# A change to a kernel

A Trainium2 kernel in Tile for eight cores. Each change is traced through the code before it is run; then its result is given, and at the end why.

## The inputs

From the reference program:

~~~python
kernel_name = 'mk_adaln_d2_jaxref_r8_a4f2d6'
~~~

The reference program's inputs, by name, type and shape, before any split over the cores:

~~~text
L0_attn_q: bfloat16 [8, 512, 128]
L0_attn_wq: bfloat16 [128, 128]
L0_attn_wk: bfloat16 [128, 128]
L0_attn_wv: bfloat16 [128, 128]
L0_attn_wo: bfloat16 [128, 128]
L0_ffn_uzman_embeddings: bfloat16 [8, 128]
L0_ffn_W1: bfloat16 [8, 128, 512]
L0_ffn_b1: bfloat16 [8, 512]
L0_ffn_W2: bfloat16 [8, 512, 128]
L0_ffn_b2: bfloat16 [8, 128]
L0_ffn_onbellek_durumu: bfloat16 [8]
L0_c: bfloat16 [8, 128]
L0_wmod: bfloat16 [128, 768]
L1_attn_W_qkv: bfloat16 [384, 128]
L1_ffn_W1: bfloat16 [8, 128, 512]
L1_ffn_b1: bfloat16 [8, 512]
L1_ffn_W2: bfloat16 [8, 512, 128]
L1_ffn_b2: bfloat16 [8, 128]
L1_ffn_Wr: bfloat16 [128, 8]
L1_ffn_br: bfloat16 [8]
L1_c: bfloat16 [8, 128]
L1_wmod: bfloat16 [128, 768]
~~~

## The kernel

This version passes the check below.

~~~python
import concourse.bass as bass
import concourse.tile as tile
from concourse import mybir
from concourse.masks import make_identity
F32 = mybir.dt.float32
BF = mybir.dt.bfloat16
FR = mybir.dt.float32r
AF = mybir.ActivationFunctionType
OP = mybir.AluOpType
AX = mybir.AxisListType
ALL = ("core_a", "core_b", "hbm")
BIG = 1.0e30
def input_shard_spec():
    return {
        "L0_attn_q": (ALL, None, None),
        "L0_c": (ALL, None),
        "L1_c": (ALL, None),
    }
def kernel(tc, ins, outs):
    nc = tc.nc
    V, S, G, T = nc.vector, nc.scalar, nc.gpsimd, nc.tensor
    with (
        tc.sbuf_pool(name="const", bufs=1) as cp,
        tc.sbuf_pool(name="work", bufs=2) as wp,
        tc.sbuf_pool(name="att", bufs=4) as ap,
        tc.sbuf_pool(name="hid", bufs=4) as hp,
        tc.psum_pool(name="pbig", bufs=4) as pbig,
        tc.psum_pool(name="pmid", bufs=2) as pmid,
        tc.psum_pool(name="psml", bufs=2) as psml,
    ):
        def big(shape, dt=F32):
            return pbig.tile(shape, dt, tag="b", name="pb_")
        def mid(shape, dt=F32):
            return pmid.tile(shape, dt, tag="b", name="pm_")
        def sml(shape, dt=F32):
            return psml.tile(shape, dt, tag="b", name="ps_")
        every = cp.tile([128, 2, 8, 256], BF, name="every")
        mine = cp.tile([128, 2, 256], BF, name="mine")
        with tc.manual_schedule():
            cT = cp.tile([128, 2], BF, name="cT")
            for l in range(2):
                S.dma_start(out=cT[:, l:l + 1], in_=ins[f"L{l}_c"][:, :].rearrange("a k -> k a"))
            x0 = cp.tile([128, 4, 128], BF, name="x0")
            nc.sync.dma_start(out=x0[:], in_=ins["L0_attn_q"][0].rearrange("(p j) d -> p j d", j=4))
            wmod = []
            for l in range(2):
                wmod.append(cp.tile([128, 768], BF, name=f"wmod{l}"))
            nc.sync.dma_start(out=wmod[0][:], in_=ins["L0_wmod"][:, :])
            wA = cp.tile([128, 4, 128], BF, name="wA")
            for i, n in enumerate(["wq", "wk", "wv", "wo"]):
                nc.sync.dma_start(out=wA[:, i, :], in_=ins["L0_attn_" + n][:, :])
            W1, W2 = [], []
            for l in range(2):
                W1.append(cp.tile([128, 8, 512], BF, name=f"W1_{l}"))
                W2.append(cp.tile([128, 8, 4, 128], BF, name=f"W2_{l}"))
            def load_w(l, hh):
                es = slice(4 * hh, 4 * hh + 4)
                nc.sync.dma_start(out=W2[l][:, es], in_=ins[f"L{l}_ffn_W2"][es].rearrange("e (p c) d -> p e c d", c=4))
                nc.sync.dma_start(out=W1[l][:, es, :], in_=ins[f"L{l}_ffn_W1"][es].rearrange("e d h -> d e h"))
            b1sb, b2sb = [], []
            for l in range(2):
                b1sb.append(cp.tile([8, 512], BF, name=f"b1sb{l}"))
                b2sb.append(cp.tile([8, 128], BF, name=f"b2sb{l}"))
            emb = cp.tile([8, 128], BF, name="emb")
            onb = cp.tile([128, 8], BF, name="onb")
            brb = cp.tile([128, 8], BF, name="brb")
            wr = cp.tile([128, 8], BF, name="wr")
            wB = cp.tile([128, 3, 128], BF, name="wB")
            load_w(0, 0)
            nc.sync.dma_start(out=wmod[1][:], in_=ins["L1_wmod"][:, :])
            nc.sync.dma_start(out=emb[:], in_=ins["L0_ffn_uzman_embeddings"][:, :])
            nc.sync.dma_start(out=b1sb[0][:], in_=ins["L0_ffn_b1"][:, :])
            nc.sync.dma_start(out=b2sb[0][:], in_=ins["L0_ffn_b2"][:, :])
            nc.sync.dma_start(out=onb[:], in_=ins["L0_ffn_onbellek_durumu"][:].unsqueeze(0).to_broadcast([128, 8]))
            load_w(0, 1)
            nc.sync.dma_start(out=wB[:], in_=ins["L1_attn_W_qkv"].rearrange("(i e) d -> e i d", i=3))
            nc.sync.dma_start(out=b1sb[1][:], in_=ins["L1_ffn_b1"][:, :])
            nc.sync.dma_start(out=b2sb[1][:], in_=ins["L1_ffn_b2"][:, :])
            nc.sync.dma_start(out=brb[:], in_=ins["L1_ffn_br"][:].unsqueeze(0).to_broadcast([128, 8]))
            nc.sync.dma_start(out=wr[:], in_=ins["L1_ffn_Wr"][:, :])
            load_w(1, 0)
            load_w(1, 1)
            eps = cp.tile([128, 1], F32, name="eps")
            V.memset(eps[:], 1e-5)
            dum = cp.tile([128, 1], F32, name="dum")
            S.preload_act_table_set("natural_log_exp_and_others")
            onesb = cp.tile([128, 128], BF, name="onesb")
            V.memset(onesb[:], 1.0)
            onesr = cp.tile([128, 128], FR, name="onesr")
            V.tensor_copy(onesr[:], onesb[:])
            mhalf = cp.tile([128, 4], F32, name="mhalf")
            V.memset(mhalf[:], -0.5)
            half = cp.tile([128, 4], F32, name="half")
            V.memset(half[:], 0.5)
            idf = cp.tile([128, 128], F32, name="idf")
            make_identity(nc, idf[:])
            idb = cp.tile([128, 128], BF, name="idb")
            V.tensor_copy(idb[:], idf[:])
            e1 = cp.tile([128, 2], F32, name="e1m")
            S.activation(e1[:], cT[:], AF.Exp, scale=-1.0)
            G.tensor_scalar(e1[:], e1[:], 1.0, None, OP.add)
            sf = cp.tile([128, 2], F32, name="sf")
            V.reciprocal(e1[:], e1[:])
            G.tensor_tensor(sf[:], cT[:], e1[:], OP.mult)
            sl = cp.tile([128, 2, 2], BF, name="sl")
            G.tensor_copy(sl[:, :, 0], sf[:])
            G.tensor_tensor(sl[:, :, 1], sf[:], sl[:, :, 0], OP.subtract)
            mod = [None, None]
            def modulation(l):
                pm = sml([128, 6, 2])
                for i in range(6):
                    T.matmul(pm[:, i, :], wmod[l][:, i * 128:(i + 1) * 128], sl[:, l, :], start=True, stop=True)
                m = cp.tile([128, 6], F32, name=f"mod{l}")
                V.tensor_reduce(m[:], pm[:], AX.X, OP.add)
                V.tensor_scalar(m[:, 1:6:3], m[:, 1:6:3], 1.0, None, OP.add)
                s2 = cp.tile([128, 2], F32, name=f"s2_{l}")
                gab = cp.tile([128, 2], F32, name=f"gab_{l}")
                g = m[:, 2:6:3]
                V.tensor_scalar(s2[:], g, 0.0, -0.5, OP.is_ge, OP.add)
                V.scalar_tensor_tensor(gab[:], g, -1.0, g, OP.mult, OP.max)
                V.tensor_scalar(gab[:], gab[:], 2.0, 0.5, OP.mult, OP.max)
                V.tensor_tensor(gab[:], gab[:], s2[:], OP.mult)
                mod[l] = (m, gab)
            def stats(x, mv, j):
                st = ap.tile([128, 6], F32, name="st")
                V.bn_stats(st[:], x[:, j, :])
                V.bn_aggr(mv[:, j, :], st[:])
            def rstd_act(mv, rs, js):
                lnv = wp.tile([128, 4], F32, name="lnv")
                S.activation(lnv[:, js], mv[:, js, 1], AF.Ln, bias=eps[:])
                S.activation(rs[:, js], lnv[:, js], AF.Exp, scale=-0.5)
            def rstd_pool(mv, rs, js):
                G.tensor_scalar(rs[:, js], mv[:, js, 1], 1e-5, None, OP.add)
                G.tensor_tensor(rs[:, js], rs[:, js], mhalf[:, js], OP.pow)
            def xnorm_v(xn, x, mv, rs, j):
                V.tensor_scalar(xn[:, j, :], x[:, j, :], mv[:, j, 0:1], rs[:, j:j + 1], OP.subtract, OP.mult)
            def xnorm_s(xn, x, rs, nmr, j):
                S.activation(xn[:, j, :], x[:, j, :], AF.Identity, bias=nmr[:, j:j + 1], scale=rs[:, j:j + 1])
            def nmr_(mv, rs, nmr, js):
                V.scalar_tensor_tensor(nmr[:, js], mv[:, js, 0], -1.0, rs[:, js], OP.mult, OP.mult)
            def lnset(nm):
                return (wp.tile([128, 4, 2], F32, name=nm + "mv"), wp.tile([128, 4], F32, name=nm + "rs"),
                        wp.tile([128, 4], F32, name=nm + "nmr"))
            def prep_b1(l):
                pb = sml([128, 4, 8], BF)
                for c in range(4):
                    T.transpose(pb[:, c, :], b1sb[l][:].rearrange("e (p c) -> e c p", c=4)[:, c, :], idb[0:8, 0:8])
                t = cp.tile([128, 4, 8], F32, name=f"b1T{l}")
                V.tensor_copy(t[:], pb[:])
                return t
            def prep_gb(l):
                dg = cp.tile([128, 128], FR, name=f"dg{l}")
                V.tensor_scalar(dg[:], idf[:], mod[l][1][:, 1:2], None, OP.mult)
                pg = sml([128, 128])
                T.matmul(pg[:], onesr[:], dg[:], start=True, stop=True)
                gbb = cp.tile([128, 128], BF, name=f"gbb{l}")
                V.tensor_copy(gbb[:], pg[:])
                b2g = cp.tile([8, 128], F32 if l else FR, name=f"b2g{l}")
                V.tensor_tensor(b2g[:], b2sb[l][:], pg[0:8, :], OP.mult)
                W2g = cp.tile([128, 8, 4, 128], BF, name=f"W2g{l}")
                for e in range(8):
                    G.tensor_tensor(W2g[:, e], W2[l][:, e], gbb[:].unsqueeze(1).to_broadcast([128, 4, 128]), OP.mult)
                return b2g, W2g
            mv, rs, nmr = lnset("a0")
            for j in range(4):
                stats(x0, mv, j)
            rstd_act(mv, rs, slice(0, 4))
            modulation(0)
            nmr_(mv, rs, nmr, slice(0, 4))
            xn = wp.tile([128, 4, 128], F32, name="xnf")
            for j in (2, 3):
                xnorm_s(xn, x0, rs, nmr, j)
            for j in (0, 1):
                xnorm_v(xn, x0, mv, rs, j)
            m0, gab0 = mod[0]
            pa = sml([128, 128])
            T.matmul(pa[:], wA[:, 0, :], wA[:, 1, :], start=True, stop=True)
            A0 = cp.tile([128, 128], FR, name="A0")
            S.activation(A0[:], pa[:], AF.Copy, scale=8.0 ** -0.5)
            pv = mid([128, 128], BF)
            T.transpose(pv[:], wA[:, 2, :], idb[:])
            wvT0 = cp.tile([128, 128], FR, name="wvT0")
            S.copy(wvT0[:], pv[:])
            pt = sml([128, 4, 128])
            for j in range(4):
                T.transpose(pt[:, j, :], xn[:, j, :], idf[:])
            hT = wp.tile([128, 512], FR, name="hT0")
            hTv = hT[:].rearrange("d (p j) -> d p j", j=4)
            src = pt[:].rearrange("d j p -> d p j")
            V.tensor_scalar(hTv[:, 0:64, :], src[:, 0:64, :], m0[:, 1:2], m0[:, 0:1], OP.mult, OP.add)
            S.activation(hTv[:, 64:128, :], src[:, 64:128, :], AF.Identity, bias=m0[:, 0:1], scale=m0[:, 1:2])
            pg = mid([128, 512])
            for q in range(2):
                T.matmul(pg[:, 256 * q:256 * q + 256], A0[:], hT[:, 256 * q:256 * q + 256], start=True, stop=True)
            GT = wp.tile([128, 512], FR, name="GT0")
            S.copy(GT[:, 0:256], pg[:, 0:256])
            V.tensor_copy(GT[:, 256:512], pg[:, 256:512])
            pS = []
            def score0(i):
                t = big([128, 512])
                T.matmul(t[:], GT[:, 128 * i:128 * i + 128], hT[:], start=True, stop=True)
                pS.append(t)
            score0(0)
            score0(1)
            pv = sml([128, 4, 128])
            for k in range(4):
                T.matmul(pv[:, k, :], hT[:, k * 128:(k + 1) * 128], wvT0[:], start=True, stop=True)
            score0(2)
            wog = cp.tile([128, 128], F32, name="wog")
            V.tensor_scalar(wog[:], wA[:, 3, :], gab0[:, 0:1], None, OP.mult)
            pw = sml([128, 128])
            T.transpose(pw[:], wog[:], idf[:])
            V0 = wp.tile([128, 4, 128], FR, name="V0")
            S.copy(V0[:], pv[:])
            woT = cp.tile([128, 128], F32, name="woT")
            S.copy(woT[:], pw[:])
            P = [None] * 4
            wj = [None] * 4
            Z = [None] * 4
            def soft0(i):
                nm = ap.tile([128, 1], F32, name="nm")
                V.tensor_reduce(nm[:], pS[i][:], AX.X, OP.max, negate=True)
                P[i] = ap.tile([128, 512], FR, name="P0")
                sm = ap.tile([128, 1], F32, name="sm")
                S.activation(P[i][:], pS[i][:], AF.Exp, bias=nm[:], accum_out=sm[:])
                return sm
            def wscale(i, sm):
                rc = ap.tile([128, 1], F32, name="rc")
                V.reciprocal(rc[:], sm[:])
                wj[i] = ap.tile([128, 128], FR, name="wj")
                V.tensor_scalar(wj[i][:], woT[:], rc[:], None, OP.mult)
            def zmat(i, eng):
                pz = mid([128, 4, 128])
                for k in range(4):
                    T.matmul(pz[:, k, :], P[i][:, k * 128:(k + 1) * 128], wj[i][:], start=True, stop=True)
                return pz
            Zt = [wp.tile([128, 4, 2, 128], FR, name="Z") for _ in range(2)]
            def zev(i, pz, eng):
                dst = Zt[i // 2][:, :, i % 2, :]
                if eng == "s":
                    S.copy(dst, pz[:])
                else:
                    V.tensor_copy(dst, pz[:])
            x1 = wp.tile([128, 4, 128], F32, name="x1")
            mvb, rsb, nmrb = lnset("b0")
            def ymat(h):
                py = sml([128, 2, 128])
                for k in range(4):
                    T.matmul(py[:], V0[:, k, :], Zt[h][:, k], start=(k == 0), stop=(k == 3))
                return py
            def x1make(h, py):
                for jj in range(2):
                    j = 2 * h + jj
                    V.tensor_tensor(x1[:, j, :], py[:, jj, :], x0[:, j, :], OP.add)
                    stats(x1, mvb, j)
            b1T = [prep_b1(0), None]
            b2g0, W2g0 = prep_gb(0)
            W2g = [W2g0, None]
            embf = cp.tile([8, 2, 128], F32, name="embf")
            G.tensor_copy(embf[:, 0, :], emb[:])
            esq = cp.tile([8, 128], F32, name="esq")
            en = cp.tile([8, 1], F32, name="en")
            G.tensor_tensor(esq[:], embf[:, 0, :], embf[:, 0, :], OP.mult)
            V.tensor_reduce(en[:], esq[:], AX.X, OP.add)
            G.tensor_tensor(en[:], en[:], half[0:8, 0:1], OP.pow)
            G.tensor_scalar(en[:], en[:], 1e-8, None, OP.add)
            V.reciprocal(en[:], en[:])
            V.tensor_scalar(embf[:, 1, :], embf[:, 0, :], en[:], None, OP.mult)
            pe = sml([128, 2, 8])
            for k in range(2):
                T.transpose(pe[:, k, :], embf[:, k, :], idf[0:8, 0:8])
            rw0 = cp.tile([128, 16], F32, name="rw0")
            V.tensor_copy(rw0[:], pe[:].rearrange("p a b -> p (a b)"))
            onb01 = cp.tile([128, 8], F32, name="onb01")
            V.tensor_scalar(onb01[:], onb[:], 0.1, None, OP.mult)
            s0 = soft0(0)
            s1 = soft0(1)
            wscale(0, s0)
            z0 = zmat(0, None)
            score0(3)
            wscale(1, s1)
            z1 = zmat(1, None)
            s2 = soft0(2)
            zev(0, z0, "s")
            zev(1, z1, "s")
            s3 = soft0(3)
            wscale(2, s2)
            z2 = zmat(2, None)
            wscale(3, s3)
            y0 = ymat(0)
            z3 = zmat(3, None)
            zev(2, z2, "s")
            x1make(0, y0)
            zev(3, z3, "s")
            lo, hi = slice(0, 2), slice(2, 4)
            rstd_act(mvb, rsb, lo)
            y1 = ymat(1)
            S.preload_act_table_set("gelu_and_others")
            xnb = wp.tile([128, 4, 128], F32, name="xnf")
            nmr_(mvb, rsb, nmrb, lo)
            xnorm_s(xnb, x1, rsb, nmrb, 0)
            xnorm_v(xnb, x1, mvb, rsb, 1)
            def moe_T(l, xn, h, hT, hF, engs):
                m = mod[l][0]
                pt = sml([128, 2, 128])
                for jj in range(2):
                    T.transpose(pt[:, jj, :], xn[:, 2 * h + jj, :], idf[:])
                src = pt[:].rearrange("d j p -> d (j p)")
                c = slice(256 * h, 256 * h + 256)
                V.tensor_scalar(hT[:, c], src, m[:, 4:5], m[:, 3:4], OP.mult, OP.add)
                S.activation(hF[:, c], src, AF.Identity, bias=m[:, 3:4], scale=m[:, 4:5])
            def up(l, e, hid, hT, h, plan):
                if h is None:
                    for c in range(4):
                        ph = big([128, 512])
                        T.matmul(ph[:], W1[l][:, e].rearrange("d (p c) -> d c p", c=4)[:, c, :], hT[:], start=True, stop=True)
                        act(l, e, c, hid[:, c, :], ph[:], plan[c])
                else:
                    tk = slice(256 * h, 256 * h + 256)
                    for cc in range(2):
                        ph = big([128, 2, 256])
                        for c in range(2):
                            T.matmul(ph[:, c, :], W1[l][:, e].rearrange("d (p c) -> d c p", c=4)[:, 2 * cc + c, :], hT[:, tk], start=True, stop=True)
                        for c in range(2):
                            act(l, e, 2 * cc + c, hid[:, 2 * cc + c, tk], ph[:, c, :], plan[2 * cc + c])
            def act(l, e, c, dst, src, eng):
                b = b1T[l][:, c, e:e + 1]
                if eng == "s":
                    S.activation(dst, src, AF.Gelu if l == 0 else AF.Relu, bias=b)
                else:
                    V.tensor_scalar(dst, src, b, 0.0, OP.add, OP.max)
            def down(l, e, hid, js):
                po = mid([128, len(js), 128])
                for n, j in enumerate(js):
                    for c in range(4):
                        T.matmul(po[:, n, :], hid[:, c, j * 128:(j + 1) * 128], W2g[l][:, e, c, :], start=(c == 0), stop=(c == 3))
                return po
            hTm = wp.tile([128, 512], BF, name="hTm")
            hF = wp.tile([128, 512], F32, name="hF")
            moe_T(0, xnb, 0, hTm, hF, None)
            hids = {}
            for e in range(2):
                hids[e] = hp.tile([128, 4, 512], BF, name="hid")
            up(0, 0, hids[0], hTm, 0, "ssss")
            x1make(1, y1)
            rstd_pool(mvb, rsb, hi)
            for j in (2, 3):
                xnorm_v(xnb, x1, mvb, rsb, j)
            up(0, 1, hids[1], hTm, 0, "ssss")
            moe_T(0, xnb, 1, hTm, hF, None)
            up(0, 0, hids[0], hTm, 1, "ssss")
            b8 = [128, 4, 8]
            sq = wp.tile([128, 512], BF, name="sq")
            G.tensor_tensor(sq[:], hF[:], hF[:], OP.mult)
            pr = sml([128, 4, 32])
            for j in range(4):
                T.matmul(pr[:, j, 0:16], hF[:, j * 128:(j + 1) * 128], rw0[:], start=True, stop=True)
            up(0, 1, hids[1], hTm, 1, "ssss")
            pn = sml([128, 4])
            for j in range(4):
                T.matmul(pn[:, j:j + 1], sq[:, j * 128:(j + 1) * 128], onesb[:, 0:1], start=True, stop=True)
            nq = wp.tile([128, 4], F32, name="nq")
            V.tensor_copy(nq[:], pn[:])
            G.tensor_tensor(nq[:], nq[:], half[:], OP.pow)
            V.tensor_scalar(nq[:], nq[:], 1e-8, None, OP.add)
            V.reciprocal(nq[:], nq[:])
            r = wp.tile([128, 4, 16], F32, name="r")
            V.tensor_copy(r[:], pr[:, :, 0:16])
            sc = wp.tile(b8, F32, name="sc")
            mn = wp.tile([128, 4], F32, name="mn")
            V.tensor_reduce(mn[:], r[:, :, 0:8], AX.X, OP.min)
            tmp = wp.tile(b8, F32, name="tmp")
            V.tensor_tensor(tmp[:], r[:, :, 0:8], mn[:].unsqueeze(2).to_broadcast(b8), OP.is_equal)
            V.tensor_tensor(sc[:], r[:, :, 8:16], nq[:].unsqueeze(2).to_broadcast(b8), OP.mult)
            V.tensor_tensor(sc[:], sc[:], onb01[:].unsqueeze(1).to_broadcast(b8), OP.add)
            V.scalar_tensor_tensor(sc[:], tmp[:], -BIG, sc[:], OP.mult, OP.add)
            m1 = wp.tile([128, 4], F32, name="m1")
            V.tensor_reduce(m1[:], sc[:], AX.X, OP.max)
            e1 = wp.tile(b8, F32, name="e1")
            V.tensor_tensor(e1[:], sc[:], m1[:].unsqueeze(2).to_broadcast(b8), OP.is_equal)
            V.scalar_tensor_tensor(sc[:], e1[:], -BIG, sc[:], OP.mult, OP.add)
            m2 = wp.tile([128, 4], F32, name="m2")
            V.tensor_reduce(m2[:], sc[:], AX.X, OP.max)
            e2 = wp.tile(b8, F32, name="e2")
            V.tensor_tensor(e2[:], sc[:], m2[:].unsqueeze(2).to_broadcast(b8), OP.is_equal)
            V.tensor_tensor(m1[:], m1[:], m2[:], OP.subtract)
            w1 = wp.tile([128, 4], F32, name="w1")
            S.activation(w1[:], m1[:], AF.Tanh, scale=0.5)
            w2 = wp.tile([128, 4], F32, name="w2")
            V.tensor_scalar(w2[:], w1[:], -0.5, 0.5, OP.mult, OP.add)
            V.tensor_scalar(w1[:], w1[:], 0.5, 0.5, OP.mult, OP.add)
            V.tensor_tensor(e1[:], e1[:], w1[:].unsqueeze(2).to_broadcast(b8), OP.mult)
            V.tensor_tensor(e2[:], e2[:], w2[:].unsqueeze(2).to_broadcast(b8), OP.mult)
            w = wp.tile(b8, F32, name="w")
            V.tensor_tensor(w[:], e1[:], e2[:], OP.add)
            def acc_init(w, cst, x, js, acc):
                pw_ = sml([8, len(js), 128])
                for n, j in enumerate(js):
                    T.transpose(pw_[:, n, :], w[:, j, :], idf[:])
                wT = wp.tile([8, 4, 128], FR, name="wT")
                V.tensor_copy(wT[:, 0:len(js), :], pw_[:])
                pb = sml([128, len(js), 128])
                for n, j in enumerate(js):
                    T.matmul(pb[:, n, :], wT[:, n, :], cst[:], start=True, stop=True)
                V.tensor_tensor(acc[:, js[0]:js[-1] + 1, :], pb[:], x[:, js[0]:js[-1] + 1, :], OP.add)
            def combine(po, w, e, js, acc, out=None):
                for n, j in enumerate(js):
                    V.scalar_tensor_tensor((out or acc)[:, j, :], po[:, n, :], w[:, j, e:e + 1], acc[:, j, :], OP.mult, OP.add)
            acc = wp.tile([128, 4, 128], F32, name="acc0")
            x2 = acc
            J4 = [0, 1, 2, 3]
            mvc, rsc, nmrc = lnset("a1")
            L1 = {}
            def prep_L1_a():
                modulation(1)
            def prep_L1_b():
                b1T[1] = prep_b1(1)
                L1["b2g"], W2g[1] = prep_gb(1)
                pa = sml([128, 128])
                T.matmul(pa[:], wB[:, 0, :], wB[:, 1, :], start=True, stop=True)
                L1["A"] = cp.tile([128, 128], BF, name="A1")
                V.tensor_scalar(L1["A"][:], pa[:], 128.0 ** -0.5, None, OP.mult)
            def prep_L1_c():
                wvg = cp.tile([128, 128], BF, name="wvg")
                V.tensor_scalar(wvg[:], wB[:, 2, :], mod[1][1][:, 0:1], None, OP.mult)
                pv = sml([128, 128], BF)
                T.transpose(pv[:], wvg[:], idb[:])
                L1["wvT"] = cp.tile([128, 128], BF, name="wvT1")
                V.tensor_copy(L1["wvT"][:], pv[:])
                L1["rw"] = cp.tile([128, 8], F32, name="rw1")
                G.tensor_copy(L1["rw"][:], wr[:])
                L1["br"] = cp.tile([128, 8], F32, name="brf")
                G.tensor_copy(L1["br"][:], brb[:])
                rb = cp.tile([128, 4, 8], BF, name="rb")
                V.tensor_scalar(rb[:], b1T[1][:], 0.0, None, OP.max)
                L1["rb"] = rb
            def prep_L1_d():
                pc = sml([128, 8])
                for e in range(8):
                    for c in range(4):
                        T.matmul(pc[:, e:e + 1], W2g[1][:, e, c, :], L1["rb"][:, c, e:e + 1], start=(c == 0), stop=(c == 3))
                cT_ = cp.tile([128, 8], F32, name="cT_")
                V.tensor_copy(cT_[:], pc[:])
                pc2 = sml([8, 128])
                T.transpose(pc2[:], cT_[:], idf[:])
                cE = cp.tile([8, 128], F32, name="cE")
                V.tensor_copy(cE[:], pc2[:])
                cS = cp.tile([8, 128], F32, name="cS")
                V.tensor_tensor(cS[:], cE[:], L1["b2g"][:], OP.add)
                onesf8 = cp.tile([8, 8], F32, name="onesf8")
                G.memset(onesf8[:], 1.0)
                pc3 = sml([8, 128])
                T.matmul(pc3[:], onesf8[:], cS[:], start=True, stop=True)
                L1["Cd"] = cp.tile([8, 128], FR, name="Cd")
                V.tensor_tensor(L1["Cd"][:], pc3[:], cE[:], OP.subtract)
            for e in range(2, 8):
                hids[e] = hp.tile([128, 4, 512], BF, name="hid")
                if e == 2:
                    up(0, 2, hids[2], hTm, None, "ssss")
                    po = down(0, 0, hids[0], J4)
                    acc_init(w, b2g0, x1, J4, acc)
                    combine(po, w, 0, J4, acc)
                else:
                    up(0, e, hids[e], hTm, None, "ssss")
                po = down(0, e - 1, hids[e - 1], J4)
                combine(po, w, e - 1, J4, acc)
                if e == 3:
                    prep_L1_a()
                if e == 4:
                    prep_L1_b()
                if e == 5:
                    prep_L1_c()
            S.preload_act_table_set("natural_log_exp_and_others")
            po = down(0, 7, hids[7], J4)
            for j in J4:
                V.scalar_tensor_tensor(acc[:, j, :], po[:, j, :], w[:, j, 7:8], acc[:, j, :], OP.mult, OP.add)
                stats(x2, mvc, j)
                if j == 1:
                    rstd_act(mvc, rsc, lo)
            rstd_act(mvc, rsc, hi)
            prep_L1_d()
            m1c = mod[1][0]
            xn = wp.tile([128, 4, 128], BF, name="xn1")
            for j in range(2):
                xnorm_v(xn, x2, mvc, rsc, j)
            nmr_(mvc, rsc, nmrc, hi)
            xnorm_s(xn, x2, rsc, nmrc, 2)
            xnorm_v(xn, x2, mvc, rsc, 3)
            hT = wp.tile([128, 512], BF, name="hT1")
            for h in range(2):
                pt = sml([128, 2, 128], BF)
                for jj in range(2):
                    T.transpose(pt[:, jj, :], xn[:, 2 * h + jj, :], idb[:])
                src = pt[:].rearrange("d j p -> d (j p)")
                dst = hT[:, 256 * h:256 * h + 256]
                if h == 0:
                    S.activation(dst, src, AF.Identity, bias=m1c[:, 0:1], scale=m1c[:, 1:2])
                else:
                    V.tensor_scalar(dst, src, m1c[:, 1:2], m1c[:, 0:1], OP.mult, OP.add)
            pg = mid([128, 512])
            for q in range(2):
                T.matmul(pg[:, 256 * q:256 * q + 256], L1["A"][:], hT[:, 256 * q:256 * q + 256], start=True, stop=True)
            GT = wp.tile([128, 512], BF, name="GT1")
            S.copy(GT[:, 0:256], pg[:, 0:256])
            V.tensor_copy(GT[:, 256:512], pg[:, 256:512])
            Va = wp.tile([128, 4, 136], BF, name="V1")
            G.memset(Va[:, :, 128:130], 1.0)
            pv = mid([128, 4, 128])
            for k in range(4):
                T.matmul(pv[:, k, :], hT[:, k * 128:(k + 1) * 128], L1["wvT"][:], start=True, stop=True)
            S.copy(Va[:, :, 0:128], pv[:])
            x3 = wp.tile([128, 4, 128], F32, name="x3")
            mvd, rsd, nmrd = lnset("b1")
            def scores(h):
                dg = wp.tile([128, 2, 128], BF, name="dgm")
                for ii in range(2):
                    i = 2 * h + ii
                    t = big([128, 512])
                    T.matmul(t[:], GT[:, 128 * i:128 * i + 128], hT[:], start=True, stop=True)
                    nm = ap.tile([128, 1], F32, name="nm")
                    V.tensor_reduce(nm[:], t[:], AX.X, OP.max, negate=True)
                    V.tensor_scalar(dg[:, ii, :], idb[:], nm[:], None, OP.mult)
                return dg
            def st_mm(h):
                ts = []
                for kk in range(2):
                    t = big([128, 2, 256])
                    for k in range(2):
                        T.matmul(t[:, k, :], hT[:, (2 * kk + k) * 128:(2 * kk + k + 1) * 128], GT[:, 256 * h:256 * h + 256], start=(k == 0), stop=False)
                    ts.append(t)
                return ts
            def dg_exp(h, dg, ts):
                PT = wp.tile([128, 4, 256], BF, name="PT")
                for kk in range(2):
                    T.matmul(ts[kk][:], onesb[:], dg[:].rearrange("p i q -> p (i q)").unsqueeze(1).to_broadcast([128, 2, 256]), start=False, stop=True)
                    S.activation(PT[:, 2 * kk:2 * kk + 2, :], ts[kk][:], AF.Exp)
                return PT
            def pvm(h, PT):
                po = mid([128, 2, 130])
                for ii in range(2):
                    for k in range(4):
                        T.matmul(po[:, ii, :], PT[:, k, 128 * ii:128 * ii + 128], Va[:, k, 0:130], start=(k == 0), stop=(k == 3))
                for ii in range(2):
                    j = 2 * h + ii
                    rc = ap.tile([128, 1], F32, name="rc")
                    V.reciprocal(rc[:], po[:, ii, 128:129])
                    V.scalar_tensor_tensor(x3[:, j, :], po[:, ii, 0:128], rc[:], x2[:, j, :], OP.mult, OP.add)
                    stats(x3, mvd, j)
            dga = scores(0)
            ta = st_mm(0)
            PTa = dg_exp(0, dga, ta)
            dgb = scores(1)
            tb = st_mm(1)
            pvm(0, PTa)
            PTb = dg_exp(1, dgb, tb)
            rstd_act(mvd, rsd, lo)
            xn = wp.tile([128, 4, 128], F32, name="xnf")
            hTm = wp.tile([128, 512], BF, name="hTm")
            hF = wp.tile([128, 512], F32, name="hF")
            acc = wp.tile([128, 4, 128], F32, name="acc1")
            wl = wp.tile(b8, F32, name="wl")
            def ln_half(h):
                js = slice(2 * h, 2 * h + 2)
                nmr_(mvd, rsd, nmrd, js)
                xnorm_v(xn, x3, mvd, rsd, 2 * h)
                xnorm_s(xn, x3, rsd, nmrd, 2 * h + 1)
                moe_T(1, xn, h, hTm, hF, None)
            def route_half(h):
                js = slice(2 * h, 2 * h + 2)
                b4 = [128, 2, 8]
                pr = sml([128, 2, 32])
                for n in range(2):
                    j = 2 * h + n
                    T.matmul(pr[:, n, 0:8], hF[:, j * 128:(j + 1) * 128], L1["rw"][:], start=True, stop=True)
                lg = wp.tile(b4, F32, name="lg")
                V.tensor_tensor(lg[:], pr[:, :, 0:8], L1["br"][:].unsqueeze(1).to_broadcast(b4), OP.add)
                mx = wp.tile([128, 2], F32, name="mx")
                V.tensor_reduce(mx[:], lg[:], AX.X, OP.max)
                V.tensor_tensor(wl[:, js, :], lg[:], mx[:].unsqueeze(2).to_broadcast(b4), OP.is_equal)
                acc_init(wl, L1["Cd"], x3, [2 * h, 2 * h + 1], acc)
            ln_half(0)
            mv_ = mine[:].rearrange("p h (j d) -> p (h j) d", j=2)
            order = [(h, e) for h in range(2) for e in range(8)]
            prev = None
            for n, (h, e) in enumerate(order):
                hid = hp.tile([128, 4, 512], BF, name="hid")
                up(1, e, hid, hTm, h, "sssv" if e else "ssvv")
                if n == 0:
                    pvm(1, PTb)
                if e == 0:
                    route_half(h)
                if n == 1:
                    rstd_act(mvd, rsd, hi)
                if n == 3:
                    ln_half(1)
                if prev is not None:
                    ph_, pe_, phid = prev
                    js = [2 * ph_, 2 * ph_ + 1]
                    po = down(1, pe_, phid, js)
                    combine(po, wl, pe_, js, acc, mv_ if pe_ == 7 else None)
                prev = (h, e, hid)
            ph_, pe_, phid = prev
            js = [2, 3]
            po = down(1, pe_, phid, js)
            combine(po, wl, pe_, js, acc, mv_)
        with tc.collective(replica_groups=[list(range(8))], shared_outs=[every[:]], sems=2) as cc:
            incs = []
            for h in range(2):
                incs.append(cc.remote_dma_broadcast_einops(every[:, h], mine[:, h], remote_sem=cc.sems[h], repeat="R p f -> S p R f"))
            for h in range(2):
                cc.wait_inc(cc.sems[h], incs[h], acquire=[every[:, h]])
        for h in range(2):
            nc.sync.dma_start(out=outs[0].rearrange("r (p h j) d -> h p r (j d)", j=2, h=2)[h], in_=every[:, h])
~~~

## The check

Each version is built for the chip and then run in the instruction-level simulator with its race detector on. The run must end, and the outputs must be finite and agree with the reference within bounds. A version can fail by a data race, a semaphore race, a deadlock, NaN or inf, wrong values, a read of memory that it has not written, or a refusal by the build. The simulator fills memory that was never written with NaN and refuses most reads of bytes that still belong to an earlier tile. Tile gives a tile its slot at its first write; tiles of one tag take their slots in the order in which the code first writes them, while other ready work may be reordered; a deadlock over slots is found when the kernel is built. The race detector takes semaphore waits and drains, with what follows from them, as order. Queue order serves between TensorE's matmuls and transposes, except in the row-tile case below; on another engine it does not order a compute instruction's write after an earlier compute instruction's read, whatever the distance. It also counts as data races, when nothing orders them, two engines on one PSUM bank and 32-partition quadrant, reads included; two matmuls from different row tiles of one tiling mode into one bank and quadrant; and two Pool instructions in which different Q7 cores both read or both write the same 16 partitions, the cores being counted from each operand's start partition. A wait on an engine's compute instruction covers its earlier compute instructions. Most reads of SBUF or PSUM bytes last written under another tensor's name are refused, padding included.

## Change 1, to the kernel above

~~~diff
--- before.py
+++ after.py
@@ -37,47 +37,43 @@
         every = cp.tile([128, 2, 8, 256], BF, name="every")
         mine = cp.tile([128, 2, 256], BF, name="mine")
         with tc.manual_schedule():
-            cT = cp.tile([128, 2], BF, name="cT")
-            for l in range(2):
-                S.dma_start(out=cT[:, l:l + 1], in_=ins[f"L{l}_c"][:, :].rearrange("a k -> k a"))
+            cT = [cp.tile([128, 1], BF, name=f"cT{l}") for l in range(2)]
             x0 = cp.tile([128, 4, 128], BF, name="x0")
-            nc.sync.dma_start(out=x0[:], in_=ins["L0_attn_q"][0].rearrange("(p j) d -> p j d", j=4))
-            wmod = []
-            for l in range(2):
-                wmod.append(cp.tile([128, 768], BF, name=f"wmod{l}"))
-            nc.sync.dma_start(out=wmod[0][:], in_=ins["L0_wmod"][:, :])
-            wA = cp.tile([128, 4, 128], BF, name="wA")
-            for i, n in enumerate(["wq", "wk", "wv", "wo"]):
-                nc.sync.dma_start(out=wA[:, i, :], in_=ins["L0_attn_" + n][:, :])
-            W1, W2 = [], []
-            for l in range(2):
-                W1.append(cp.tile([128, 8, 512], BF, name=f"W1_{l}"))
-                W2.append(cp.tile([128, 8, 4, 128], BF, name=f"W2_{l}"))
-            def load_w(l, hh):
-                es = slice(4 * hh, 4 * hh + 4)
-                nc.sync.dma_start(out=W2[l][:, es], in_=ins[f"L{l}_ffn_W2"][es].rearrange("e (p c) d -> p e c d", c=4))
-                nc.sync.dma_start(out=W1[l][:, es, :], in_=ins[f"L{l}_ffn_W1"][es].rearrange("e d h -> d e h"))
-            b1sb, b2sb = [], []
-            for l in range(2):
-                b1sb.append(cp.tile([8, 512], BF, name=f"b1sb{l}"))
-                b2sb.append(cp.tile([8, 128], BF, name=f"b2sb{l}"))
+            wmod = [cp.tile([128, 768], BF, name=f"wmod{l}") for l in range(2)]
+            wA = [cp.tile([128, 128], BF, name=f"wA{i}") for i in range(4)]
+            W1 = [cp.tile([128, 8, 512], BF, name=f"W1_{l}") for l in range(2)]
+            W2 = [cp.tile([128, 8, 4, 128], BF, name=f"W2_{l}") for l in range(2)]
+            b1sb = [cp.tile([8, 512], BF, name=f"b1sb{l}") for l in range(2)]
+            b2sb = [cp.tile([8, 128], BF, name=f"b2sb{l}") for l in range(2)]
             emb = cp.tile([8, 128], BF, name="emb")
             onb = cp.tile([128, 8], BF, name="onb")
             brb = cp.tile([128, 8], BF, name="brb")
             wr = cp.tile([128, 8], BF, name="wr")
             wB = cp.tile([128, 3, 128], BF, name="wB")
+            def ld(out, in_):
+                nc.sync.dma_start(out=out, in_=in_)
+            def load_w(l, hh):
+                es = slice(4 * hh, 4 * hh + 4)
+                ld(W2[l][:, es], ins[f"L{l}_ffn_W2"][es].rearrange("e (p c) d -> p e c d", c=4))
+                ld(W1[l][:, es, :], ins[f"L{l}_ffn_W1"][es].rearrange("e d h -> d e h"))
+            ld(cT[0][:], ins["L0_c"][:, :].rearrange("a k -> k a"))
+            ld(x0[:], ins["L0_attn_q"][0].rearrange("(p j) d -> p j d", j=4))
+            ld(wmod[0][:], ins["L0_wmod"][:, :])
+            for i, n in enumerate(["wq", "wk", "wv", "wo"]):
+                ld(wA[i][:], ins["L0_attn_" + n][:, :])
+            ld(emb[:], ins["L0_ffn_uzman_embeddings"][:, :])
+            ld(b1sb[0][:], ins["L0_ffn_b1"][:, :])
+            ld(b2sb[0][:], ins["L0_ffn_b2"][:, :])
+            ld(onb[:], ins["L0_ffn_onbellek_durumu"][:].unsqueeze(0).to_broadcast([128, 8]))
             load_w(0, 0)
-            nc.sync.dma_start(out=wmod[1][:], in_=ins["L1_wmod"][:, :])
-            nc.sync.dma_start(out=emb[:], in_=ins["L0_ffn_uzman_embeddings"][:, :])
-            nc.sync.dma_start(out=b1sb[0][:], in_=ins["L0_ffn_b1"][:, :])
-            nc.sync.dma_start(out=b2sb[0][:], in_=ins["L0_ffn_b2"][:, :])
-            nc.sync.dma_start(out=onb[:], in_=ins["L0_ffn_onbellek_durumu"][:].unsqueeze(0).to_broadcast([128, 8]))
             load_w(0, 1)
-            nc.sync.dma_start(out=wB[:], in_=ins["L1_attn_W_qkv"].rearrange("(i e) d -> e i d", i=3))
-            nc.sync.dma_start(out=b1sb[1][:], in_=ins["L1_ffn_b1"][:, :])
-            nc.sync.dma_start(out=b2sb[1][:], in_=ins["L1_ffn_b2"][:, :])
-            nc.sync.dma_start(out=brb[:], in_=ins["L1_ffn_br"][:].unsqueeze(0).to_broadcast([128, 8]))
-            nc.sync.dma_start(out=wr[:], in_=ins["L1_ffn_Wr"][:, :])
+            ld(cT[1][:], ins["L1_c"][:, :].rearrange("a k -> k a"))
+            ld(wmod[1][:], ins["L1_wmod"][:, :])
+            ld(wB[:], ins["L1_attn_W_qkv"].rearrange("(i e) d -> e i d", i=3))
+            ld(b1sb[1][:], ins["L1_ffn_b1"][:, :])
+            ld(b2sb[1][:], ins["L1_ffn_b2"][:, :])
+            ld(brb[:], ins["L1_ffn_br"][:].unsqueeze(0).to_broadcast([128, 8]))
+            ld(wr[:], ins["L1_ffn_Wr"][:, :])
             load_w(1, 0)
             load_w(1, 1)
             eps = cp.tile([128, 1], F32, name="eps")
@@ -96,23 +92,30 @@
             make_identity(nc, idf[:])
             idb = cp.tile([128, 128], BF, name="idb")
             V.tensor_copy(idb[:], idf[:])
-            e1 = cp.tile([128, 2], F32, name="e1m")
-            S.activation(e1[:], cT[:], AF.Exp, scale=-1.0)
-            G.tensor_scalar(e1[:], e1[:], 1.0, None, OP.add)
-            sf = cp.tile([128, 2], F32, name="sf")
-            V.reciprocal(e1[:], e1[:])
-            G.tensor_tensor(sf[:], cT[:], e1[:], OP.mult)
-            sl = cp.tile([128, 2, 2], BF, name="sl")
-            G.tensor_copy(sl[:, :, 0], sf[:])
-            G.tensor_tensor(sl[:, :, 1], sf[:], sl[:, :, 0], OP.subtract)
             mod = [None, None]
-            def modulation(l):
+            def mod_exp(l):
+                e1 = cp.tile([128, 1], F32, name=f"e1m{l}")
+                S.activation(e1[:], cT[l][:], AF.Exp, scale=-1.0)
+                return e1
+            def mod_sl(l, e1):
+                sf = cp.tile([128, 1], F32, name=f"sf{l}")
+                sl = cp.tile([128, 2], BF, name=f"sl{l}")
+                V.tensor_scalar(e1[:], e1[:], 1.0, None, OP.add)
+                V.reciprocal(e1[:], e1[:])
+                V.tensor_tensor(sf[:], cT[l][:], e1[:], OP.mult)
+                V.tensor_copy(sl[:, 0:1], sf[:])
+                V.tensor_tensor(sl[:, 1:2], sf[:], sl[:, 0:1], OP.subtract)
+                return sl
+            def mod_mm(l, sl):
                 pm = sml([128, 6, 2])
                 for i in range(6):
-                    T.matmul(pm[:, i, :], wmod[l][:, i * 128:(i + 1) * 128], sl[:, l, :], start=True, stop=True)
+                    T.matmul(pm[:, i, :], wmod[l][:, i * 128:(i + 1) * 128], sl[:], start=True, stop=True)
                 m = cp.tile([128, 6], F32, name=f"mod{l}")
                 V.tensor_reduce(m[:], pm[:], AX.X, OP.add)
                 V.tensor_scalar(m[:, 1:6:3], m[:, 1:6:3], 1.0, None, OP.add)
+                mod[l] = [m, None]
+            def mod_g(l):
+                m = mod[l][0]
                 s2 = cp.tile([128, 2], F32, name=f"s2_{l}")
                 gab = cp.tile([128, 2], F32, name=f"gab_{l}")
                 g = m[:, 2:6:3]
@@ -120,7 +123,7 @@
                 V.scalar_tensor_tensor(gab[:], g, -1.0, g, OP.mult, OP.max)
                 V.tensor_scalar(gab[:], gab[:], 2.0, 0.5, OP.mult, OP.max)
                 V.tensor_tensor(gab[:], gab[:], s2[:], OP.mult)
-                mod[l] = (m, gab)
+                mod[l][1] = gab
             def stats(x, mv, j):
                 st = ap.tile([128, 6], F32, name="st")
                 V.bn_stats(st[:], x[:, j, :])
@@ -148,70 +151,107 @@
                 t = cp.tile([128, 4, 8], F32, name=f"b1T{l}")
                 V.tensor_copy(t[:], pb[:])
                 return t
-            def prep_gb(l):
+            b2g, W2g = [None, None], [None, None]
+            def prep_gb(l, eng):
                 dg = cp.tile([128, 128], FR, name=f"dg{l}")
-                V.tensor_scalar(dg[:], idf[:], mod[l][1][:, 1:2], None, OP.mult)
+                if eng == "s":
+                    S.activation(dg[:], idf[:], AF.Copy, scale=mod[l][1][:, 1:2])
+                else:
+                    V.tensor_scalar(dg[:], idf[:], mod[l][1][:, 1:2], None, OP.mult)
                 pg = sml([128, 128])
                 T.matmul(pg[:], onesr[:], dg[:], start=True, stop=True)
                 gbb = cp.tile([128, 128], BF, name=f"gbb{l}")
-                V.tensor_copy(gbb[:], pg[:])
-                b2g = cp.tile([8, 128], F32 if l else FR, name=f"b2g{l}")
-                V.tensor_tensor(b2g[:], b2sb[l][:], pg[0:8, :], OP.mult)
-                W2g = cp.tile([128, 8, 4, 128], BF, name=f"W2g{l}")
-                for e in range(8):
-                    G.tensor_tensor(W2g[:, e], W2[l][:, e], gbb[:].unsqueeze(1).to_broadcast([128, 4, 128]), OP.mult)
-                return b2g, W2g
+                (S.copy if eng == "s" else V.tensor_copy)(gbb[:], pg[:])
+                b2g[l] = cp.tile([8, 128], F32 if l else FR, name=f"b2g{l}")
+                V.tensor_tensor(b2g[l][:], b2sb[l][:], pg[0:8, :], OP.mult)
+                W2g[l] = cp.tile([128, 8, 4, 128], BF, name=f"W2g{l}")
+                return gbb
+            def w2scale(l, gbb, es):
+                for e in es:
+                    G.tensor_tensor(W2g[l][:, e], W2[l][:, e], gbb[:].unsqueeze(1).to_broadcast([128, 4, 128]), OP.mult)
+            def prep_router0():
+                embf = cp.tile([8, 2, 128], F32, name="embf")
+                G.tensor_copy(embf[:, 0, :], emb[:])
+                esq = cp.tile([8, 128], F32, name="esq")
+                en = cp.tile([8, 1], F32, name="en")
+                G.tensor_tensor(esq[:], embf[:, 0, :], embf[:, 0, :], OP.mult)
+                V.tensor_reduce(en[:], esq[:], AX.X, OP.add)
+                G.tensor_tensor(en[:], en[:], half[0:8, 0:1], OP.pow)
+                G.tensor_scalar(en[:], en[:], 1e-8, None, OP.add)
+                V.reciprocal(en[:], en[:])
+                G.tensor_scalar(embf[:, 1, :], embf[:, 0, :], en[:], None, OP.mult)
+                pe = sml([128, 2, 8])
+                for k in range(2):
+                    T.transpose(pe[:, k, :], embf[:, k, :], idf[0:8, 0:8])
+                rw0 = cp.tile([128, 16], F32, name="rw0")
+                V.tensor_copy(rw0[:], pe[:].rearrange("p a b -> p (a b)"))
+                onb01 = cp.tile([128, 8], F32, name="onb01")
+                G.tensor_scalar(onb01[:], onb[:], 0.1, None, OP.mult)
+                return rw0, onb01
             mv, rs, nmr = lnset("a0")
+            e1 = mod_exp(0)
             for j in range(4):
                 stats(x0, mv, j)
+                if j == 1:
+                    sl = mod_sl(0, e1)
             rstd_act(mv, rs, slice(0, 4))
-            modulation(0)
+            pa = sml([128, 128])
+            T.matmul(pa[:], wA[0][:], wA[1][:], start=True, stop=True)
             nmr_(mv, rs, nmr, slice(0, 4))
             xn = wp.tile([128, 4, 128], F32, name="xnf")
-            for j in (2, 3):
-                xnorm_s(xn, x0, rs, nmr, j)
             for j in (0, 1):
                 xnorm_v(xn, x0, mv, rs, j)
-            m0, gab0 = mod[0]
-            pa = sml([128, 128])
-            T.matmul(pa[:], wA[:, 0, :], wA[:, 1, :], start=True, stop=True)
+            xnorm_s(xn, x0, rs, nmr, 2)
+            xnorm_s(xn, x0, rs, nmr, 3)
+            mod_mm(0, sl)
+            m0 = mod[0][0]
             A0 = cp.tile([128, 128], FR, name="A0")
             S.activation(A0[:], pa[:], AF.Copy, scale=8.0 ** -0.5)
-            pv = mid([128, 128], BF)
-            T.transpose(pv[:], wA[:, 2, :], idb[:])
+            hT = wp.tile([128, 512], FR, name="hT0")
+            for h in range(2):
+                pt = mid([128, 2, 128])
+                for jj in range(2):
+                    T.transpose(pt[:, jj, :], xn[:, 2 * h + jj, :], idf[:])
+                src = pt[:].rearrange("d j p -> d (j p)")
+                dst = hT[:, 256 * h:256 * h + 256]
+                if h == 0:
+                    V.tensor_scalar(dst, src, m0[:, 1:2], m0[:, 0:1], OP.mult, OP.add)
+                else:
+                    S.activation(dst, src, AF.Identity, bias=m0[:, 0:1], scale=m0[:, 1:2])
+            pv = sml([128, 128], BF)
+            T.transpose(pv[:], wA[2][:], idb[:])
             wvT0 = cp.tile([128, 128], FR, name="wvT0")
-            S.copy(wvT0[:], pv[:])
-            pt = sml([128, 4, 128])
-            for j in range(4):
-                T.transpose(pt[:, j, :], xn[:, j, :], idf[:])
-            hT = wp.tile([128, 512], FR, name="hT0")
-            hTv = hT[:].rearrange("d (p j) -> d p j", j=4)
-            src = pt[:].rearrange("d j p -> d p j")
-            V.tensor_scalar(hTv[:, 0:64, :], src[:, 0:64, :], m0[:, 1:2], m0[:, 0:1], OP.mult, OP.add)
-            S.activation(hTv[:, 64:128, :], src[:, 64:128, :], AF.Identity, bias=m0[:, 0:1], scale=m0[:, 1:2])
-            pg = mid([128, 512])
+            V.tensor_copy(wvT0[:], pv[:])
+            mod_g(0)
+            gab0 = mod[0][1]
+            GT = wp.tile([128, 512], FR, name="GT0")
+            hTq = hT[:].rearrange("d (j p) -> d p j", j=4)
+            pgs = []
             for q in range(2):
-                T.matmul(pg[:, 256 * q:256 * q + 256], A0[:], hT[:, 256 * q:256 * q + 256], start=True, stop=True)
-            GT = wp.tile([128, 512], FR, name="GT0")
-            S.copy(GT[:, 0:256], pg[:, 0:256])
-            V.tensor_copy(GT[:, 256:512], pg[:, 256:512])
+                pg = mid([128, 256])
+                T.matmul(pg[:], A0[:], hTq[:, 64 * q:64 * q + 64, :], start=True, stop=True)
+                pgs.append(pg)
+            S.copy(GT[:, 0:256], pgs[0][:])
+            V.tensor_copy(GT[:, 256:512], pgs[1][:])
             pS = []
             def score0(i):
                 t = big([128, 512])
                 T.matmul(t[:], GT[:, 128 * i:128 * i + 128], hT[:], start=True, stop=True)
                 pS.append(t)
+            pv = sml([128, 4, 128])
+            for k in range(2):
+                T.matmul(pv[:, k, :], hT[:, k * 128:(k + 1) * 128], wvT0[:], start=True, stop=True)
             score0(0)
             score0(1)
-            pv = sml([128, 4, 128])
-            for k in range(4):
+            for k in range(2, 4):
                 T.matmul(pv[:, k, :], hT[:, k * 128:(k + 1) * 128], wvT0[:], start=True, stop=True)
             score0(2)
             wog = cp.tile([128, 128], F32, name="wog")
-            V.tensor_scalar(wog[:], wA[:, 3, :], gab0[:, 0:1], None, OP.mult)
+            S.activation(wog[:], wA[3][:], AF.Copy, scale=gab0[:, 0:1])
             pw = sml([128, 128])
             T.transpose(pw[:], wog[:], idf[:])
+            gbb0 = prep_gb(0, "s")
             V0 = wp.tile([128, 4, 128], FR, name="V0")
-            S.copy(V0[:], pv[:])
             woT = cp.tile([128, 128], F32, name="woT")
             S.copy(woT[:], pw[:])
             P = [None] * 4
@@ -253,28 +293,12 @@
                     j = 2 * h + jj
                     V.tensor_tensor(x1[:, j, :], py[:, jj, :], x0[:, j, :], OP.add)
                     stats(x1, mvb, j)
+            s0 = soft0(0)
+            S.copy(V0[:], pv[:])
+            s1 = soft0(1)
+            rw0, onb01 = prep_router0()
+            w2scale(0, gbb0, range(0, 6))
             b1T = [prep_b1(0), None]
-            b2g0, W2g0 = prep_gb(0)
-            W2g = [W2g0, None]
-            embf = cp.tile([8, 2, 128], F32, name="embf")
-            G.tensor_copy(embf[:, 0, :], emb[:])
-            esq = cp.tile([8, 128], F32, name="esq")
-            en = cp.tile([8, 1], F32, name="en")
-            G.tensor_tensor(esq[:], embf[:, 0, :], embf[:, 0, :], OP.mult)
-            V.tensor_reduce(en[:], esq[:], AX.X, OP.add)
-            G.tensor_tensor(en[:], en[:], half[0:8, 0:1], OP.pow)
-            G.tensor_scalar(en[:], en[:], 1e-8, None, OP.add)
-            V.reciprocal(en[:], en[:])
-            V.tensor_scalar(embf[:, 1, :], embf[:, 0, :], en[:], None, OP.mult)
-            pe = sml([128, 2, 8])
-            for k in range(2):
-                T.transpose(pe[:, k, :], embf[:, k, :], idf[0:8, 0:8])
-            rw0 = cp.tile([128, 16], F32, name="rw0")
-            V.tensor_copy(rw0[:], pe[:].rearrange("p a b -> p (a b)"))
-            onb01 = cp.tile([128, 8], F32, name="onb01")
-            V.tensor_scalar(onb01[:], onb[:], 0.1, None, OP.mult)
-            s0 = soft0(0)
-            s1 = soft0(1)
             wscale(0, s0)
             z0 = zmat(0, None)
             score0(3)
@@ -295,6 +319,7 @@
             lo, hi = slice(0, 2), slice(2, 4)
             rstd_act(mvb, rsb, lo)
             y1 = ymat(1)
+            e1_1 = mod_exp(1)
             S.preload_act_table_set("gelu_and_others")
             xnb = wp.tile([128, 4, 128], F32, name="xnf")
             nmr_(mvb, rsb, nmrb, lo)
@@ -344,6 +369,7 @@
             up(0, 0, hids[0], hTm, 0, "ssss")
             x1make(1, y1)
             rstd_pool(mvb, rsb, hi)
+            w2scale(0, gbb0, (6, 7))
             for j in (2, 3):
                 xnorm_v(xnb, x1, mvb, rsb, j)
             up(0, 1, hids[1], hTm, 0, "ssss")
@@ -351,7 +377,7 @@
             up(0, 0, hids[0], hTm, 1, "ssss")
             b8 = [128, 4, 8]
             sq = wp.tile([128, 512], BF, name="sq")
-            G.tensor_tensor(sq[:], hF[:], hF[:], OP.mult)
+            V.tensor_tensor(sq[:], hF[:], hF[:], OP.mult)
             pr = sml([128, 4, 32])
             for j in range(4):
                 T.matmul(pr[:, j, 0:16], hF[:, j * 128:(j + 1) * 128], rw0[:], start=True, stop=True)
@@ -412,10 +438,12 @@
             mvc, rsc, nmrc = lnset("a1")
             L1 = {}
             def prep_L1_a():
-                modulation(1)
+                mod_mm(1, mod_sl(1, e1_1))
+                mod_g(1)
             def prep_L1_b():
                 b1T[1] = prep_b1(1)
-                L1["b2g"], W2g[1] = prep_gb(1)
+                gbb1 = prep_gb(1, "v")
+                w2scale(1, gbb1, range(8))
                 pa = sml([128, 128])
                 T.matmul(pa[:], wB[:, 0, :], wB[:, 1, :], start=True, stop=True)
                 L1["A"] = cp.tile([128, 128], BF, name="A1")
@@ -446,7 +474,7 @@
                 cE = cp.tile([8, 128], F32, name="cE")
                 V.tensor_copy(cE[:], pc2[:])
                 cS = cp.tile([8, 128], F32, name="cS")
-                V.tensor_tensor(cS[:], cE[:], L1["b2g"][:], OP.add)
+                V.tensor_tensor(cS[:], cE[:], b2g[1][:], OP.add)
                 onesf8 = cp.tile([8, 8], F32, name="onesf8")
                 G.memset(onesf8[:], 1.0)
                 pc3 = sml([8, 128])
@@ -458,7 +486,7 @@
                 if e == 2:
                     up(0, 2, hids[2], hTm, None, "ssss")
                     po = down(0, 0, hids[0], J4)
-                    acc_init(w, b2g0, x1, J4, acc)
+                    acc_init(w, b2g[0], x1, J4, acc)
                     combine(po, w, 0, J4, acc)
                 else:
                     up(0, e, hids[e], hTm, None, "ssss")
~~~

### Trace

1. The diff, in order.
- Loads: `cT` becomes two [128,1] tiles and `wA` four [128,128] tiles. All loads go through `ld` on the sync queue, in a new order.
- Modulation: split into `mod_exp`, `mod_sl`, `mod_mm`, `mod_g`. `mod[l]` becomes a list, and `sl` becomes one [128,2] tile per layer.
- `prep_gb` gains `eng` and returns `gbb`. `b2g` and `W2g` become lists, and the scaling moves to `w2scale`. `prep_router0` becomes a function.
- Layer-0 front: `pa` is first in `sml`, `pt` is two `mid` tiles, `hT` columns go from (p j) to (j p), `pg` is two `mid` tiles reading `hTq`, `wvT0` uses `sml`, and `wog` moves to ScalarE.
- `gbb0 = prep_gb(0, "s")` now stands between the transpose into `pw` and `S.copy(woT[:], pw[:])`. `S.copy(V0[:], pv[:])` moves after `soft0(0)`.
- Router preparation, `w2scale(0, gbb0, range(0, 6))` and `prep_b1(0)` follow `soft0(1)`. Experts 6 and 7 are scaled later.
- `mod_exp(1)` precedes the gelu preload, `sq` moves to VectorE, and layer 1 uses the new helpers.

2. Loads. Do all reads still have a writer? `cT[0]`, `cT[1]` and `wA[0..3]` are each written whole by one `ld`, and every read uses the new names. `wB`, `wr`, `brb`, `emb` and `onb` keep their names and full writes. `load_w` still runs for (0,0), (0,1), (1,0), (1,1), covering experts 0..7 of both layers. This closes.

3. Modulation arithmetic. `mod_exp` gives exp(-c). `mod_sl` adds 1, takes the reciprocal and multiplies by c. It then writes columns 0 and 1 of `sl` as the BF high part and the remainder. `mod_mm` writes pm [128,6,2], reduced over the last axis as before. `mod_g` needs `mod[l][0]`, set by `mod_mm`. For layer 0, `mod_g(0)` runs before `gab0 = mod[0][1]` and before `prep_gb`. For layer 1, `prep_L1_a` at e == 3 precedes `prep_L1_b` at e == 4. The order of definitions holds.

4. The new column order of `hT`. Does attention still pair keys with values?
- Column 128*j+p now holds token 4p+j. `hTq` is `rearrange("d (j p) -> d p j", j=4)`, so `GT` column 4p+j is token 4p+j, and query order is unchanged.
- Scores have columns in (j p) order. `pv[:, k, :]` uses `hT` chunk k, and `zmat` uses `P` chunk k, so both have key 128k+p on partition p. The sum over keys is the same set.
- Query block i still ends in `py[:, jj, :]` and is added to `x0[:, j, :]`. Values hold.
- The moving operand is [128,64,4] against an output [128,256]: 256 elements each. No printed line says whether a builder check compares the dimensions, so this remains a small risk.

5. `mid` slots in the front. Two slots: `pt` h=0 and `pt` h=1 fill them. VectorE reads the first and ScalarE the second, both before the `pg` matmuls in the code. `pg` q=0 and q=1 then take those slots and are read by `S.copy` and `V.tensor_copy`. Next comes `zmat(0)`. No reader of an old tile stands behind the new writer's dependents. This closes.

6. `sml` slots in the front, bufs=2, by first write.
- `pa` takes slot 0. Its reader is `S.activation(A0[:], pa[:], ...)`.
- `pm` takes slot 1. Its reader is `V.tensor_reduce` in `mod_mm`.
- `pv` BF for `wA[2]` takes whichever of the two slots is free first; call it slot 0 from here. Its reader is `V.tensor_copy(wvT0[:], pv[:])`.
- `pv` [128,4,128] for V0 takes slot 1. Its reader is `S.copy(V0[:], pv[:])`, now after `s0 = soft0(0)`.
- `pw` takes slot 0 after `wvT0`. Its reader is `S.copy(woT[:], pw[:])`.
- `pg` inside `prep_gb(0, "s")` is the third tile in this stretch. Both slots are held by `pv` and `pw`.

7. Which comes free first, and who stands in front of it? In code order on ScalarE, after `wog`: `S.activation(dg[:], idf[:], AF.Copy, ...)`, `S.copy(gbb[:], pg[:])`, `S.copy(woT[:], pw[:])`, the Exp of `soft0(0)`, `S.copy(V0[:], pv[:])`.
- `T.matmul(pg[:], onesr[:], dg[:], ...)` needs slot 0 or 1. Slot 0 needs `S.copy(woT)` done; slot 1 needs `S.copy(V0)` done.
- Both of those stand behind `S.copy(gbb[:], pg[:])` on ScalarE, which reads what that matmul writes. The Trainium skill states that ScalarE's queue is strict FIFO.
- The cycle is: the matmul into `pg` waits for `pw` to be released, `pw` waits for `S.copy(woT)`, that waits behind `S.copy(gbb)`, and that waits for the matmul.

8. Could the scheduler lift `S.copy(woT)` ahead? It is ready as soon as the transpose into `pw` is done, and ordinary scheduling may move ready work, which would free slot 0. The whole block stands under `with tc.manual_schedule():`, whose name says that the code's order is the schedule. Its body is not printed, so this is an inference. In the kernel before the change, `S.copy(V0[:], pv[:])` and `S.copy(woT[:], pw[:])` both stand before `prep_b1(0)` takes the next `sml` tile, so that order never needed lifting.

9. Could the request be satisfied by another slot? `sml` always uses `tag="b"` of `psml`, bufs=2; `pmid` and `pbig` are separate pools. Each slot is one bank, and 4+2+2 takes all eight banks. No third slot exists.

10. The remaining places, briefly.
- `prep_router0`: `G.tensor_scalar(embf[:, 1, :], embf[:, 0, :], en[:], ...)` has all operands in SBUF on partitions 0..7, legal for Pool. `pe` is read by VectorE at once.
- `w2scale` for experts 0..5 precedes `down(0, 0, ...)`, and experts 6 and 7 are scaled before the loop reaches them.
- `mod_exp(1)` uses Exp before the gelu set is loaded, and `e1_1` is a separate name from the later `e1`.
- `sq` on VectorE writes BF from `hF`, both in SBUF.
- In layer 1, `prep_gb(1, "v")` has `pg` read by VectorE, with earlier `sml` tiles already read. `prep_L1_d` reads `b2g[1]`, set at e == 4.
- SBUF growth is a few small tiles.

11. Weighing. Values, names and engines hold. The one serious finding is the third live `sml` tile, with its reader queued ahead of the readers that would release a slot. If code order holds under `manual_schedule`, the cycle is certain and is found when the kernel is built, before any data moves. The competing outcome is a pass, if the scheduler hoists the copy of `woT`. The forecast is a deadlock over the `psml` slots.

Verdict before the run: it deadlocks (chance of passing: 10 in 100).

### Result

The version deadlocked.

~~~text
concourse.bass_interp.DeadlockException: Deadlock detected!
Tile ps__276 (needed by I-277, InstMatmult from kernel.py::162) is waiting for a slot of tag 'b' of pool 'psml' (bufs=2); all of that tag's slots are held by ps__259, ps__272.
If the tiles on a line above must be live at the same time, raise bufs= for their tag or give some of them another tag.
Core 0, ins I-279, InstTensorCopy from kernel.py::164 deadlocked waiting for instruction I-277, InstMatmult from kernel.py::162 to complete in instruction I-279
Core 0, ins I-281, InstTensorTensor from kernel.py::166 deadlocked waiting for instruction I-279, InstTensorCopy from kernel.py::164 to complete in instruction I-281
Core 0, ins I-285, InstTensorCopy from kernel.py::256 deadlocked waiting for instruction I-279, InstTensorCopy from kernel.py::164 to start in instruction I-285
Core 0, ins I-293, InstTensorReduce from kernel.py::262 deadlocked waiting for instruction I-281, InstTensorTensor from kernel.py::166 to start in instruction I-293
Core 0, ins I-296, InstActivation from kernel.py::265 deadlocked waiting for instruction I-293, InstTensorReduce from kernel.py::262 to complete in instruction I-296
Core 0, ins I-296, InstActivation from kernel.py::265 deadlocked waiting for instruction I-285, InstTensorCopy from kernel.py::256 to start in instruction I-296
Core 0, ins I-297, InstTensorCopy from kernel.py::297 deadlocked waiting for instruction I-296, InstActivation from kernel.py::265 to start in instruction I-297
Core 0, ins I-299, InstTensorReduce from kernel.py::262 deadlocked waiting for instruction I-293, InstTensorReduce from kernel.py::262 to start in instruction I-299
Core 0, ins I-302, InstActivation from kernel.py::265 deadlocked waiting for instruction I-299, InstTensorReduce from kernel.py::262 to complete in instruction I-302
Core 0, ins I-302, InstActivation from kernel.py::265 deadlocked waiting for i
~~~

## Trying a fix

Steps 6 and 7 found it: `ps__276` is `pg` in `prep_gb`, `ps__259` and `ps__272` are `pv` and `pw`; I-277, I-279 and I-285 are the matmul, `S.copy(gbb[:], pg[:])` and `S.copy(woT[:], pw[:])`. The `woT` copy must precede `prep_gb`; ScalarE keeps the work.

~~~diff
--- before.py
+++ after.py
@@ -251,8 +251,8 @@
             pw = sml([128, 128])
             T.transpose(pw[:], wog[:], idf[:])
-            gbb0 = prep_gb(0, "s")
             V0 = wp.tile([128, 4, 128], FR, name="V0")
             woT = cp.tile([128, 128], F32, name="woT")
             S.copy(woT[:], pw[:])
+            gbb0 = prep_gb(0, "s")
             P = [None] * 4
             wj = [None] * 4
~~~

The copy into `woT` now frees the slot of `pw` before `pg` asks for it, while `pv` keeps the other until `S.copy(V0[:], pv[:])`. The later `pe` and `pb` find both earlier readers ahead of them. No count or space total changes. The remaining risk is a fault that the deadlock hid, such as the strided moving operand `hTq` or the permuted key order; both trace as sound, so a pass is expected. Chance of passing: 87 in 100.

The patched version passed the check.

The run confirms that, with the `woT` copy ahead of `prep_gb`, the build orders everything and the check passes; it was not run on a chip. The patch cures the fault and keeps the rest of the change: it gives up only queuing `dg` and `gbb` before that copy. "The `woT` copy must precede `prep_gb`" is too strong: by the code, moving `S.copy(V0[:], pv[:])` ahead of it would free a slot too.

## Why change 1 failed

The deciding rule is that a tile whose tag has no free slot can take one only after the last use of a tile that holds one. Under a manual schedule, if every such reader stands, on one in-order engine, behind the reader of the waiting tile, nothing can move. The message shows the slots and, by its waits "to start", the kept code order; the Trainium skill adds that ScalarE is strict FIFO.

The build stops while the instructions are being ordered, so no program exists and nothing reaches a chip.

The trace in hindsight. Steps 6 and 7 decided it, and they hold. Step 8 rested on a guess about `manual_schedule`, whose body is not printed; the message's wait "to start" settles that the `woT` copy was not lifted. Step 4 left open whether the [128,64,4] moving operand against a [128,256] output is accepted; the patched version keeps those lines, so the build and the check accept it.

To carry over. When an evacuating copy is moved later or a helper that allocates PSUM is inserted under a manual schedule, count the live tiles of that tag. If they exceed `bufs`, check that at least one reader whose end releases a slot does not itself depend on the tile that waits for it, neither through its own engine's queue nor through other engines.
